# A change to a kernel

A Trainium2 kernel in raw Bass. Each change is traced through the code before it is run; then its result is given, and at the end why.

## The inputs

The reference program's inputs, by name, type and shape:

~~~text
x: float32 [1250, 512]
src: int32 [20000]
dst: int32 [20000]
edge_attr_4: float32 [20000, 4]
edge_attr_8: float32 [20000, 8]
L0_gnn_Wq: float32 [512, 512]
L0_gnn_Wk: float32 [512, 512]
L0_gnn_Wv: float32 [512, 512]
L0_gnn_Wo: float32 [512, 512]
L0_gnn_ln1_g: float32 [512]
L0_gnn_ln1_b: float32 [512]
L0_gnn_ln2_g: float32 [512]
L0_gnn_ln2_b: float32 [512]
L0_gnn_W1: float32 [512, 256]
L0_gnn_b1: float32 [256]
L0_gnn_W2: float32 [256, 512]
L0_gnn_b2: float32 [512]
L0_ffn_gate_w: float32 [8, 512]
L0_ffn_gate_b: float32 [8]
L0_ffn_w1: float32 [8, 512, 2048]
L0_ffn_b1: float32 [8, 2048]
L0_ffn_w2: float32 [8, 2048, 512]
L0_ffn_b2: float32 [8, 512]
L1_gnn_W_up0: float32 [128, 128]
L1_gnn_W_up1: float32 [128, 128]
L1_gnn_W_mlp1: float32 [8, 64]
L1_gnn_W_mlp2: float32 [64, 64]
L1_gnn_W_mlp3: float32 [64, 64]
L1_gnn_W_mlp4: float32 [64, 512]
L1_gnn_W_out0: float32 [256, 128]
L1_gnn_W_out1: float32 [256, 128]
L1_ffn_Wr_sp: float32 [512, 8]
L1_ffn_br_sp: float32 [8]
L1_ffn_Wr_fq: float32 [512, 8]
L1_ffn_br_fq: float32 [8]
L1_ffn_Ws1: float32 [512, 256]
L1_ffn_bs1: float32 [256]
L1_ffn_Ws2: float32 [256, 512]
L1_ffn_bs2: float32 [512]
L1_ffn_W1_sp: float32 [8, 512, 256]
L1_ffn_b1_sp: float32 [8, 256]
L1_ffn_W2_sp: float32 [8, 256, 512]
L1_ffn_b2_sp: float32 [8, 512]
L1_ffn_W1_fq: float32 [8, 512, 256]
L1_ffn_b1_fq: float32 [8, 256]
L1_ffn_W2_fq: float32 [8, 256, 512]
L1_ffn_b2_fq: float32 [8, 512]
~~~

## The kernel

This version passes the check below. Parts that the changes do not touch are left out, as marked.

~~~python
import math
from contextlib import ExitStack
import concourse.bass as bass
from concourse import mybir
F32 = mybir.dt.float32
F16 = mybir.dt.float16
F32R = mybir.dt.float32r
I32 = mybir.dt.int32
U32 = mybir.dt.uint32
ALU = mybir.AluOpType
ACT = mybir.ActivationFunctionType
X_AXIS = mybir.AxisListType.X
NODES, DIM, EDGES = 1250, 512, 20000
P = 125
TILES = NODES // P
KC = DIM // 128
HEADS, DK = 8, 64
LANES, EPP = 128, 2
HALFB, BLOCKS, REGIONS, REGION, CRING = 64, 2 * TILES, 4, 1024, 8
EMAIN = EDGES // LANES
ETAIL = EDGES - EMAIN * LANES
ECOLS = EMAIN + 1
FILLS = 4
BATCH = 16
GROUP = LANES * EPP
GROUPS = (EDGES + BLOCKS * (GROUP - 1)) // GROUP
GROUPS += GROUPS % 2
ETILES = GROUPS * EPP
SLOTS = ETILES * LANES
QUADS = -(-GROUPS // 4)
EHID = 64
ECHUNKS = -(-ETILES // 8)
REC = 16
EPS = 1e-5
CHUNKS = [(0, 512), (512, 512), (1024, NODES - 1024)]
# ... lines 36 to 41 stand in the diff
FF1 = 256
TT1 = (NODES + EXPERTS * (LANES - 1)) // LANES
TT1 += TT1 % 2
ROWS1 = TT1 * LANES
BANKS = ("sp", "fq")
SILU_2MOM = 1.679177
MUL = 128
class Chain:
    def __init__(self, engine, done):
        self.engine, self.done, self.n = engine, done, 0
    def __call__(self, instruction):
        instruction.then_inc(self.done, 1)
        self.n += 1
        self.engine.wait_ge(self.done, self.n)
def gnn_moe_gnn_moe(nc, I, out):
    top = ExitStack()
    used = {}
    def fresh(name):
        used[name] = used.get(name, 0) + 1
        return name if used[name] == 1 else f"{name}_{used[name]}"
    def tile_in(stack):
        return lambda name, shape, dt=F32: stack.enter_context(nc.sbuf_tensor(fresh(name), shape, dt))
    def bank_in(stack):
        return lambda name, shape, dt=F32: stack.enter_context(nc.psum_tensor(fresh(name), shape, dt))
    finished = []
    def sems_in(stack):
        def allocate(*names):
            handles = [nc.alloc_semaphore(name=fresh(n)) for n in names]
            stack.callback(finished.extend, handles)
            return handles
        return allocate
# ... lines 73 to 84 left out
    xin0 = dram("xin0", (EXPERTS * ROWS0 + 2 * NODES, DIM))
# ... lines 86 to 88 left out
    with top:
        sb = tile_in(top)
        X = sb("X", [P, TILES, DIM])
        FT = sb("FT", [128, KC, NODES])
        ident = sb("ident", [128, 128])
        ones = sb("ones", [128, 128])
        before = sb("before", [128, 128])
        earlier = sb("earlier", [128, 128])
        zeros = sb("zeros", [128, DIM])
# ... lines 98 to 102 left out
        def front(KT, V):
            with ExitStack() as st:
# ... lines 105 to 111 left out
                stats_done, root_done, applied, turned, turned_moved = sems_in(st)(
# ... lines 113 to 121 left out
                ge, oh, cum, again = (sb("ge", [LANES, BLOCKS + 1, ECOLS], F16), sb("oh", [LANES, BLOCKS, ECOLS], F16),
                                      sb("cum", [LANES, BLOCKS, ECOLS], F16), sb("again", [LANES, BLOCKS, ECOLS], F16))
                tmp = sb("tmp", [LANES, BLOCKS, ECOLS])
                rows, base, grp = sb("rows", [LANES, BLOCKS]), sb("base", [LANES, BLOCKS]), sb("grp", [LANES, BLOCKS])
# ... lines 126 to 133 left out
                W = [sb(f"Wqkv{i}", [128, KC, DIM]) for i in range(3)]
# ... lines 135 to 143 left out
                with nc.Block() as block:
# ... lines 145 to 171 left out
                    def _(pool):
# ... lines 173 to 185 left out
                        nc.gpsimd.affine_select(out=before[:], in_=before[:], compare_op=ALU.is_ge, fill=1.0,
                                                base=0, pattern=[[-1, 128]], channel_multiplier=1)
                        nc.gpsimd.affine_select(out=ident[:], in_=ident[:], compare_op=ALU.not_equal, fill=1.0,
                                                base=0, pattern=[[-1, 128]], channel_multiplier=1)
                        nc.gpsimd.affine_select(out=earlier[:], in_=earlier[:], compare_op=ALU.is_ge, fill=1.0,
                                                base=0, pattern=[[1, 128]], channel_multiplier=-1).then_inc(consts, 1)
# ... lines 192 to 347 left out
        def layer_norm(src, dst, gain=None, shift=None, add_to=None, turned_to=None, chunks=None, pool_work=None):
# ... lines 349 to 400 left out
        def turning(stack, src, dst, chunks, ready=None):
            chunks = chunks or [lambda t, k=k: src[:, t, 128 * k:128 * (k + 1)] for k in range(KC)]
            ps = bank_in(stack)("ps", [128, 4, 512])
            turned, moved = sems_in(stack)("turned", "moved")
# ... lines 405 to 547 left out
                S = sb("S", [P, 2, NODES])
# ... lines 549 to 626 left out
                        def step(r, par, h, earlier, after):
                            i = 2 * r + par
                            n = HEADS * i + h
                            if after >= 2:
                                pe.wait_ge(masked, n + 2)
                                ahead = (HEADS * par + h + 2) // HEADS
                                scores(ahead % 2, (h + 2) % HEADS, r + 1 + ahead // 2)
                            if earlier >= 2:
                                if h % 2 == 0:
                                    pe.wait_ge(copied, 2 * n)
                                if h == 2:
                                    pe.wait_ge(normed, i + 1)
                                values(par if h >= 2 else 1 - par, (h // 2 - 1) % PAIRS, h % 2)
                                if h == 1:
                                    spread_inverse(1 - par, i)
                            if after >= 1:
                                pe.wait_ge(copied, 2 * (n + 1))
                                pe.wait_ge(probs_ready, n + 2)
                                turn((h + 1) % HEADS)
# ... lines 646 to 688 left out
                        def step(r, par, h, earlier, after):
                            i = 2 * r + par
                            n = HEADS * i + h
                            if after >= 2:
                                dve.wait_ge(turned, 2 * (n + 1))
                                ahead = (HEADS * par + h + 2) // HEADS
                                mask(n + 2, ahead % 2, (h + 2) % HEADS, r + 1 + ahead // 2)
                            if h == 1 and earlier >= 2:
                                normalise(i - 1, 1 - par)
                            if after >= 1:
                                if earlier >= 3:
                                    dve.wait_ge(valued, pairs_before(r, par, h))
                                copy(n + 1, h + 1)
                            if h == 3 and i + 1 < TILES:
                                deepen(i + 1)
                            if h == HEADS - 1:
                                dve.wait_ge(probs_ready, n + 1)
                                nc.vector.reciprocal(rz[:], z[:, par, :]).then_inc(inverse, 1)
                                nc.vector.tensor_scalar(has[:], mx[:, par, h:h + 1], 1e20, None, ALU.is_lt).then_inc(inverse, 1)
                                dve.wait_ge(inverse, 3 * i + 2)
                                nc.vector.tensor_scalar(rz_wide[:], rz[:].unsqueeze(2).to_broadcast([P, HEADS, DK]),
                                                        has[:], None, ALU.mult).then_inc(inverse, 1)
# ... lines 711 to 733 left out
                        def step(r, par, h, earlier, after):
                            n = 2 * HEADS * r + HEADS * par + h
                            if h == 1 and earlier >= 2:
                                lift(2 * r + par - 1, 1 - par)
                            if after >= 2:
                                ahead = (HEADS * par + h + 2) // HEADS
                                exp(n + 2, ahead % 2, (h + 2) % HEADS)
                            if after >= 1:
                                if earlier >= 3:
                                    act.wait_ge(valued, pairs_before(r, par, h))
                                copy(n + 1, h + 1)
# ... lines 745 to 1016 left out
        def node_major_product(srcT, weights, k_chunks, dst, bias=None, add=None, pool_work=None):
            with ExitStack() as st:
                sb, pb = tile_in(st), bank_in(st)
                loaded, done, moved = sems_in(st)("w_loaded", "product_done", "product_moved")
                W = sb("Wnm", [128, k_chunks, DIM])
# ... lines 1022 to 1054 left out
        def feature_major_layer(srcT, weights, bias, dstT, m_chunks, function, sync_work=None, pool_work=None):
            with ExitStack() as st:
                sb, pb = tile_in(st), bank_in(st)
                loaded, turned, bias_ready, done, moved = sems_in(st)(
                    "w_loaded", "bias_turned", "bias_ready", "product_done", "product_moved")
                W = sb("Wfm", [128, KC, m_chunks * 128])
# ... lines 1061 to 1094 left out
        def gate(srcT, weights, weights_are_rows, bias, probs, best, bestI):
# ... lines 1096 to 1098 left out
            with ExitStack() as st:
                sb, pb = tile_in(st), bank_in(st)
                loaded, turned, w_ready, done, logits_in, exped, steps = sems_in(st)(
                    "w_loaded", "w_turned", "w_ready", "logits_done", "logits_in", "exped", "gate_steps")
                W = sb("Wg", [128, KC, per_tile])
# ... lines 1104 to 1108 left out
                with nc.Block() as block:
                    @block.sync
                    def _(sp):
                        for s in range(sets):
                            own = slice(EXPERTS * s, EXPERTS * (s + 1))
                            if weights_are_rows:
                                sp.dma_start(Wraw[:], weights[s]).then_inc(loaded, 16)
                            else:
                                sp.dma_start(W[:, :, own], weights[s].rearrange("(k p) n -> p k n", p=128)).then_inc(loaded, 16)
                            sp.dma_start(biasB[:, own], row(bias[s]).broadcast_to([P, EXPERTS])).then_inc(loaded, 16)
                    @block.tensor
                    def _(pe):
                        pe.wait_ge(loaded, 32 * sets)
                        if weights_are_rows:
# ... lines 1123 to 1125 left out
                            last.then_inc(turned, 1)
# ... lines 1127 to 1133 left out
                    def _(act):
                        if weights_are_rows:
                            act.wait_ge(turned, 1)
                            nc.scalar.activation(W[:], ps[:, 1, 0:KC * EXPERTS].rearrange("p (k e) -> p k e", k=KC),
                                                 ACT.Copy).then_inc(w_ready, 1)
# ... lines 1139 to 1141 left out
                    def _(dve):
                        step = Chain(dve, steps)
                        dve.wait_ge(loaded, 32 * sets)
                        dve.wait_ge(done, 1)
                        step(nc.vector.tensor_tensor(lg[:].rearrange("p (t s) e -> p t (s e)", s=sets),
                                                     ps[:P, 0, 0:TILES * per_tile].rearrange("p (t e) -> p t e", t=TILES),
                                                     biasB[:].unsqueeze(1).to_broadcast([P, TILES, per_tile]), ALU.add))
                        step(nc.vector.tensor_reduce(mx[:], lg[:], X_AXIS, ALU.max))
                        nc.vector.tensor_tensor(lg[:], lg[:], mx[:].unsqueeze(2).to_broadcast(wide),
                                                ALU.subtract).then_inc(logits_in, 1)
                        dve.wait_ge(exped, 1)
                        step(nc.vector.tensor_reduce(zs[:], probs[:], X_AXIS, ALU.add))
                        step(nc.vector.reciprocal(zs[:], zs[:]))
                        step(nc.vector.tensor_tensor(probs[:], probs[:], zs[:].unsqueeze(2).to_broadcast(wide), ALU.mult))
                        for n in range(n_rows):
                            best_of = nc.vector.max(best[:, n, :], probs[:, n, :])
                        step(best_of)
                        for n in range(n_rows):
                            index_of = nc.vector.max_index(bestI[:, n, :], best[:, n, :], probs[:, n, :])
                        step(index_of)
# ... lines 1162 to 1168 stand in the diff
                nc.gpsimd.memset(W2b[:], 0.0)
                nc.gpsimd.memset(W3b[:], 0.0).then_inc(blank, 1)
# ... lines 1171 to 1189 stand in the diff
                r, rest = divmod(step, 8)
                stage, x = divmod(rest, 2)
                batch = 2 * r + x
                cols = 64 * min(8, ETILES - 8 * batch)
                return r, stage, x, batch, cols
            def on_pe(pe, step):
                r, stage, x, batch, cols = where(step)
                if batch >= ECHUNKS:
                    return
                if step == 0:
                    pe.wait_ge(loaded, all_loaded)
# ... lines 1201 to 1212 stand in the diff
                r, stage, x, batch, cols = where(step)
                if batch >= ECHUNKS:
# ... lines 1215 to 1221 stand in the diff
                    dst = (h1[:, x, 0:cols], h2[:, x, 0:cols], h3[:, batch % 4, 0:cols])[stage - 1]
                    nc.scalar.activation(dst, banks[x][:, 0:cols], ACT.Silu, scale=scales[stage - 1]).then_inc(out[x], 1)
            def store(sp, batch):
                cols = 64 * min(8, ETILES - 8 * batch)
                sp.wait_ge(out[batch % 2], 4 * (batch // 2) + 4)
                sp.dma_start(h3_dram[:, 512 * batch:512 * batch + cols], h3[:, batch % 4, 0:cols]).then_inc(stored[batch % 4], 16)
            def all_stored(sp):
# ... lines 1229 to 1279 stand in the diff
                            step(nc.vector.tensor_tensor(oh[:, c], e8, idxF[:, :, c:c + 1].to_broadcast(wide), ALU.is_equal))
                        step(nc.vector.tensor_tensor(routed[:], oh[:, 0], oh[:, 1], ALU.add))
                        step(nc.vector.tensor_scalar(routed[:], routed[:], -1.0, None, ALU.add))
                        step(nc.vector.tensor_tensor(w8[:], oh[:, 0], best[:, :, 0:1].to_broadcast(wide), ALU.mult))
                        step(nc.vector.tensor_tensor(tmp[:], oh[:, 1], best[:, :, 1:2].to_broadcast(wide), ALU.mult))
# ... lines 1285 to 1327 stand in the diff
                            nc.tensor.transpose(ps[:EXPERTS, 0, 128 * t:128 * t + P], w8[:, t, :], ident[:P, :P])
                        for c in range(2):
                            if c == 1:
                                pe.wait_ge(first_out, 1)
# ... lines 1332 to 1370 stand in the diff
            for r in starts:
                m = min(128, target.shape[0] - r)
                sp.dma_start(target[r:r + m, :], zeros[:m, :]).then_inc(zeroed, 16)
            return 16 * len(starts)
        def row_scatter(stack, src, slots, choices, target):
            (sent,) = sems_in(stack)("rows_sent")
            def program(pool):
                for t in range(TILES):
                    for c in range(choices):
                        pool.indirect_dma_start(
                            out=target, out_offset=bass.IndirectOffsetOnAxis(ap=slots[:, t, c:c + 1], axis=0),
                            in_=src[:, t, :], in_offset=None).then_inc(sent, 16)
                pool.wait_ge(sent, 16 * TILES * choices)
            return program
# ... lines 1385 to 1395 stand in the diff
                x_loaded = sems_in(st)("x_loaded0", "x_loaded1")
# ... lines 1397 to 1409 stand in the diff
                flat = FT[:].rearrange("p k n -> p (k n)")
                xT, yT = (flat[:, KC * ROWS0 * i:KC * ROWS0 * (i + 1)].rearrange("p (k n) -> p k n", k=KC) for i in range(2))
                hid = sb("hid", [128, MC0, ROWS0])
                hid_ps, y_ps, turn_ps = pb("hid_ps", [128, 4, 512]), pb("y_ps", [128, 2, 512]), pb("turn_ps", [128, 2, 512])
                with nc.Block() as block:
                    def load_rows(sp, e, b):
                        rows = xin0[bass.ds(e * ROWS0, ROWS0), :].rearrange("(c p) d -> p c d", p=HALF0)
                        sp.dma_start(xe[b][:], rows).then_inc(x_loaded[b], 16)
                    def load_first(sp, e, b):
                        sp.dma_start(W1[b][:], I["L0_ffn_w1"][bass.ds(e, 1)].rearrange("a (k p) n -> p (a k) n", p=128)
                                     ).then_inc(w1_loaded[b], 16)
                    def load_second(sp, e, b):
                        sp.dma_start(W2[b][:], I["L0_ffn_w2"][bass.ds(e, 1)].rearrange("a (m p) n -> p (a m) n", p=128)
# ... lines 1423 to 1430 stand in the diff
                        load_second(sp, 1, 1)
                        with sp.Fori(0, EXPERTS // 2 - 1) as r:
                            for b in range(2):
                                sp.wait_ge(hid_done, MC0 * (2 * r + b + 1))
                                sp.sem_inc(tick, 1)
                                load_rows(sp, 2 * r + 2 + b, b)
                                load_first(sp, 2 * r + 2 + b, b)
                                sp.wait_ge(y_done, KC * (2 * r + b + 1))
                                sp.sem_inc(tick, 1)
                                load_second(sp, 2 * r + 2 + b, b)
                    @block.gpsimd
                    def _(pool):
                        with pool.Fori(0, EXPERTS // 2) as r:
                            for b in range(2):
                                pool.wait_ge(back_moved, 2 * (2 * r + b + 1) + 2)
                                pool.sem_inc(tick, 1)
                                rows = yout0[bass.ds((2 * r + b) * ROWS0, ROWS0), :].rearrange("(c p) d -> p c d", p=HALF0)
                                pool.dma_start(rows, ye[b][:]).then_inc(stored[b], 16)
                                pool.wait_ge(stored[b], 16 * (r + 1))
                                pool.sem_inc(y_free, 1)
                    @block.tensor
                    def _(pe):
                        pe.wait_ge(b_loaded, 32)
                        nc.tensor.transpose(y_ps[:, 0, 0:EXPERTS * MC0], b1raw[:], ident[:])
                        nc.tensor.transpose(y_ps[:, 1, 0:EXPERTS * KC], b2raw[:], ident[:EXPERTS * KC, :EXPERTS * KC]
                                            ).then_inc(b_turned, 1)
                        pe.wait_ge(b_ready, 2)
                        pe.sem_inc(back_moved, 2)
                        def turn(r, b):
                            e = 2 * r + b
                            pe.wait_ge(x_loaded[b], 16 * (r + 1))
                            for c in range(2):
# ... lines 1463 to 1467 left out
                                last.then_inc(x_turned, 1)
                        def back(e, x_tiles):
                            pe.wait_ge(y_moved, KC * (e + 1))
                            pe.wait_ge(x_moved, x_tiles)
                            for c in range(2):
# ... lines 1473 to 1475 left out
                                last.then_inc(back_done, 1)
                        def expert(r, b, is_first, is_last):
                            e = 2 * r + b
                            pe.wait_ge(w1_loaded[b], 16 * (r + 1))
                            pe.wait_ge(x_moved, 2 * (e + 1))
                            for m in range(MC0):
                                if m == 2 and not is_first:
                                    back(e - 1, 2 * (e + 1))
                                if m >= 4:
                                    pe.wait_ge(hid_moved, MC0 * e + m - 3)
# ... lines 1486 to 1488 left out
                                last.then_inc(hid_done, 1)
                            if not is_last:
                                turn(r + b, 1 - b)
                            pe.wait_ge(w2_loaded[b], 16 * (r + 1))
# ... lines 1493 to 1512 left out
                    def _(act):
# ... lines 1514 to 1517 left out
                        def rows_in(e):
# ... lines 1519 to 1548 left out
        def combine(picks, result=None):
            with ExitStack() as st:
                sb = tile_in(st)
                RING = 4
# ... lines 1553 to 1556 left out
                with nc.Block() as block:
# ... lines 1558 to 1565 left out
                    def _(pool):
                        for n, (t, source, slots, _) in enumerate(jobs):
                            if n >= RING:
                                pool.wait_ge(added, n - RING + 1)
                            pool.indirect_dma_start(
                                out=got[:, n % RING, :], out_offset=None, in_=source,
                                in_offset=bass.IndirectOffsetOnAxis(ap=slots(t), axis=0)).then_inc(arrived[n % RING], 16)
# ... lines 1573 to 1580 left out
        def mix_up(xT):
            with ExitStack() as st:
                sb, pb = tile_in(st), bank_in(st)
                loaded, done, moved, stored = sems_in(st)("w_loaded", "mixed", "mixed_moved", "mixed_stored")
                W = sb("Wup", [128, 2, MUL])
                rows = sb("rows", [P, TILES, DIM])
# ... lines 1587 to 1612 left out
        def messages(MSG):
            BATCH = 8
            FULL, REST = ETILES // BATCH, ETILES % BATCH
            OHY = 4
            with ExitStack() as st:
                sb, pb = tile_in(st), bank_in(st)
                RECS = sb("RECS", [128, ETILES, REC])
# ... lines 1620 to 1631 left out
                rows = sb("rows", [128, BATCH, DIM])
                lane = sb("lane", [128, HALFB])
                oh, ohy = sb("oh", [128, 2, BATCH, HALFB]), sb("ohy", [128, OHY, 4, HALFB])
# ... lines 1635 to 1845 left out
        def place_nodes(chosen, slots, expertI, sync_work=None):
            with ExitStack() as st:
                sb, pb = tile_in(st), bank_in(st)
                steps, oh_ready, totals = sems_in(st)("place_steps", "one_hots_ready", "totals_ready")
                wide = [P, TILES, EXPERTS]
                idxF = sb("idxF", [P, TILES])
                oh, before_me = sb("oh", wide), sb("before_me", wide)
                n, grp, gI, start = (sb("n", [P, EXPERTS]), sb("grp", [P, EXPERTS]), sb("gI", [P, EXPERTS], I32),
                                     sb("start", [P, EXPERTS]))
                slotF, ef = sb("slotF", [P, TILES]), sb("ef", [P, TT1])
# ... lines 1856 to 1904 left out
        def experts1(expertI, first):
            RING, STORES = 6, 3
            FC = FF1 // 128
            N = 2 * TT1
            with ExitStack() as st:
# ... lines 1910 to 1912 left out
                rows_in = sems_in(st)(*[f"rows_in{u}" for u in range(RING)])
                stored = sems_in(st)(*[f"rows_stored{u}" for u in range(STORES)])
                x_turned, x_moved, hid_done, hid_biased, hid_ready, hid_turned, hid_moved, y_done, y_moved = sems_in(st)(
# ... lines 1916 to 1926 left out
                with nc.Block() as block:
# ... lines 1928 to 1931 left out
                    def _(sp):
                        for n in range(N):
# ... lines 1934 to 1937 left out
                            rows = slice((n % TT1) * LANES, (n % TT1 + 1) * LANES)
# ... lines 1939 to 1946 left out
                    def _(pool):
                        for n in range(N):
                            rows = slice((n % TT1) * LANES, (n % TT1 + 1) * LANES)
# ... lines 1950 to 1954 left out
                    def _(pe):
# ... lines 1956 to 1963 left out
                        def up(n):
                            W, _, loaded = resident[n // TT1]
# ... lines 1966 to 1984 left out
                        def down(n):
                            W = resident[n // TT1][1]
# ... lines 1987 to 2006 left out
                    def _(act):
                        def x_back(n):
                            act.wait_ge(x_turned, n + 1)
                            if n >= 2:
                                act.wait_ge(hid_done, n - 1)
                            nc.scalar.activation(xT[:, n % 2, :, :], turn_ps[:, n % 2, :].rearrange("p (k n) -> p k n", k=KC),
                                                 ACT.Copy).then_inc(x_moved, 1)
                        x_back(0)
                        for s in range(N + 1):
                            if s + 1 < N:
                                x_back(s + 1)
                            if s >= 1:
                                act.wait_ge(hid_turned, s)
                                if s >= 3:
                                    act.wait_ge(y_done, s - 2)
                                nc.scalar.activation(hidT[:, (s - 1) % 2], back_ps[:, (s - 1) % 2, 0:FF1].rearrange(
                                    "p (m n) -> p m n", m=FC), ACT.Copy).then_inc(hid_moved, 1)
# ... lines 2024 to 2027 left out
                    def _(dve):
                        for s in range(N + 2):
                            if s < N:
                                dve.wait_ge(hid_done, s + 1)
# ... lines 2032 to 2035 left out
                            if s >= 2:
                                n = s - 2
                                dve.wait_ge(y_done, n + 1)
                                if n >= STORES:
                                    dve.wait_ge(stored[n % STORES], 16 * (n // STORES))
                                nc.vector.tensor_tensor(ye[n % STORES], y_ps[:, n % 2, :], b2B[n % RING][:], ALU.add
                                                        ).then_inc(y_moved, 1)
        whole_x = I["x"].rearrange("(t p) d -> p t d", p=P)
        with ExitStack() as attention:
            sb1 = tile_in(attention)
            KT, V = sb1("KT", [128, HEADS, NODES], F32R), sb1("V", [P, TILES, DIM])
            front(KT, V)
            LA = sb1("LA", [P, TILES, NODES])
            count_edges(LA)
            attend(KT, V, LA, FT)
        with ExitStack() as moe:
            sb1 = tile_in(moe)
            best, bestI = sb1("best", [P, TILES, 8]), sb1("bestI", [P, TILES, 8], U32)
            weight = sb1("weight", [P, TILES, 2])
            slot_in, slot_out = sb1("slot_in", [P, TILES, 2], I32), sb1("slot_out", [P, TILES, 2], I32)
            weights_of_first, load_first_weights = first_weights(moe)
            with ExitStack() as routing:
                sb2 = tile_in(routing)
# ... lines 2059 to 2066 stand in the diff
        with ExitStack() as graph:
            sb1 = tile_in(graph)
            with ExitStack() as up:
                sb2 = tile_in(up)
                N, NT = sb2("N", [P, TILES, DIM]), FT
                layer_norm(X, N, turned_to=NT, chunks=[lambda t: N[:, t, 0:MUL]] + [lambda t, m=m: N[:, t, MUL + m:DIM:3] for m in range(3)])
                mix_up(NT)
            MSG = sb1("MSG", [128, BLOCKS, DIM])
            messages(MSG)
            mix_out(MSG)
        with ExitStack() as ffn:
            sb1 = tile_in(ffn)
            best = sb1("best", [P, 2 * TILES, 8])
            first_bank, load_first_bank = bank_weights(ffn, BANKS[0])
            slots, experts = [], []
            for b in range(2):
                slots.append(sb1(f"slots{b}", [P, TILES, 1], I32))
                experts.append(sb1(f"expertI{b}", [P, TT1], I32))
            with ExitStack() as routing:
                sb2 = tile_in(routing)
                N, NT, hT = sb2("N", [P, TILES, DIM]), FT, sb2("hT", [128, 2, NODES])
                probs, bestI = sb2("probs", [P, 2 * TILES, EXPERTS]), sb2("bestI", [P, 2 * TILES, 8], U32)
                layer_norm(X, N, turned_to=NT)
# ... lines 2090 to 2120 left out
~~~

## The check

Each version is built for the chip and then run in the instruction-level simulator with its race detector on. The run must end, and the outputs must be finite and agree with the reference within bounds. A version can fail by a data race, a semaphore race, a deadlock, NaN or inf, wrong values, a read of memory that it has not written, or a refusal by the build. The simulator fills memory that was never written with NaN and refuses most reads of bytes that still belong to an earlier tile.

## Change 1, to the kernel above

~~~diff
--- before.py
+++ after.py
@@ -36,6 +36,7 @@
 EXPERTS = 8
 CAP0 = int(1.2 * NODES / EXPERTS)
 ROWS0 = CAP0 + 1
+SPLIT = 32
 HALF0 = ROWS0 // 2
 HID0 = 2048
 MC0 = HID0 // 128
@@ -1162,7 +1163,7 @@
         def edge_inputs(stack):
             sb = tile_in(stack)
             RECS = sb("RECS_mlp", [128, ETILES, REC])
-            W1b, W2b, W3b = sb("W1b", [2 * REC, 128]), sb("W2b", [128, 128]), sb("W3b", [128, 128])
+            W1b, W2b, W3b = sb("W1b", [128, 128]), sb("W2b", [128, 128]), sb("W3b", [128, 128])
             blank, loaded = sems_in(stack)("mlp_blank", "mlp_loaded")
             def clear(pool):
                 nc.gpsimd.memset(W1b[:], 0.0)
@@ -1171,19 +1172,21 @@
             def load(sp):
                 sp.dma_start(RECS[:], rec_dram.rearrange("(p c) w -> p c w", p=128)).then_inc(loaded, 16)
                 sp.wait_ge(blank, 1)
+                for tile in range(8):
+                    half = tile % 2
+                    sp.dma_start(W1b[REC * tile + 8:REC * (tile + 1), EHID * half:EHID * (half + 1)], I["L1_gnn_W_mlp1"]).then_inc(loaded, 16)
                 for half in range(2):
                     mine = slice(EHID * half, EHID * (half + 1))
-                    sp.dma_start(W1b[REC * half + 8:REC * (half + 1), mine], I["L1_gnn_W_mlp1"]).then_inc(loaded, 16)
                     sp.dma_start(W2b[mine, mine], I["L1_gnn_W_mlp2"]).then_inc(loaded, 16)
                     sp.dma_start(W3b[mine, mine], I["L1_gnn_W_mlp3"]).then_inc(loaded, 16)
-            return (RECS, (W1b, W2b, W3b), loaded, 16 * 7), load, clear
+            return (RECS, (W1b, W2b, W3b), loaded, 16 * 13), load, clear
         def edge_layers(stack, inputs, banks):
             RECS, W, loaded, all_loaded = inputs
             sb = tile_in(stack)
             done = sems_in(stack)("layer_done0", "layer_done1")
             out = sems_in(stack)("layer_out0", "layer_out1")
             stored = sems_in(stack)(*[f"hidden_stored{b}" for b in range(4)])
-            fT, h1, h2 = sb("fTe", [2 * REC, 2, 512]), sb("h1e", [128, 2, 512]), sb("h2e", [128, 2, 512])
+            fT, h1, h2 = sb("fTe", [128, 2, 128]), sb("h1e", [128, 2, 512]), sb("h2e", [128, 2, 512])
             h3 = sb("h3e", [128, 4, 512])
             scales = (1 / math.sqrt(8), SILU_2MOM / math.sqrt(EHID), SILU_2MOM / math.sqrt(EHID))
             def where(step):
@@ -1201,12 +1204,16 @@
                 if 4 * r + stage > 0:
                     pe.wait_ge(out[x], 4 * r + stage)
                 if stage == 0:
+                    tiles = cols // 64
+                    last = nc.tensor.transpose(banks[x][0:REC * tiles, 0:128],
+                                               RECS[:, 8 * batch:8 * batch + tiles, :].rearrange("p t w -> p (t w)"), ident[:])
+                elif stage == 1:
                     for j in range(cols // 128):
-                        last = nc.tensor.transpose(banks[x][:2 * REC, 128 * j:128 * (j + 1)],
-                                                   RECS[:, 8 * batch + 2 * j:8 * batch + 2 * j + 2, :].rearrange("p t w -> p (t w)"),
-                                                   ident[:])
+                        pair = slice(2 * REC * j, 2 * REC * (j + 1))
+                        last = nc.tensor.matmul(banks[x][:, 128 * j:128 * (j + 1)], W[0][pair, :], fT[pair, x, :], start=True, stop=True,
+                                                tile_position=(2 * REC * j, 0))
                 else:
-                    src = (fT, h1, h2)[stage - 1]
+                    src = (h1, h2)[stage - 2]
                     last = nc.tensor.matmul(banks[x][:, 0:cols], W[stage - 1][:], src[:, x, 0:cols], start=True, stop=True)
                 last.then_inc(done[x], 1)
             def on_act(act, step):
@@ -1215,7 +1222,8 @@
                     return
                 act.wait_ge(done[x], 4 * r + stage + 1)
                 if stage == 0:
-                    nc.scalar.activation(fT[:, x, 0:cols], banks[x][:2 * REC, 0:cols], ACT.Copy).then_inc(out[x], 1)
+                    used = REC * cols // 64
+                    nc.scalar.activation(fT[0:used, x, :], banks[x][0:used, 0:128], ACT.Copy).then_inc(out[x], 1)
                 else:
                     if stage == 3 and batch >= 4:
                         act.wait_ge(stored[batch % 4], 16 * (batch // 4))
@@ -1229,51 +1237,70 @@
                 for b in range(4):
                     sp.wait_ge(stored[b], 16 * len(range(b, ECHUNKS, 4)))
             return on_pe, on_act, store, all_stored
-        def place_choices(best, bestI, weight, slot_in, slot_out, sync_work, pool_work, edges):
-            SPLIT = 32
+        def place_choices(N, best, bestI, weight, slot_in, slot_out, sync_work, edges):
             with ExitStack() as st:
                 sb, pb = tile_in(st), bank_in(st)
-                steps, numbered, w8_ready, turned, first_out, rows_in, compared, ranked = sems_in(st)(
-                    "place_steps", "nodes_numbered", "w8_ready", "turned", "first_out", "rows_in", "compared", "ranked")
-                zeroed, upper_in, lower_in = sems_in(st)("zeroed", "upper_in", "lower_in")
+                steps, numbered, w8_ready, turned, first_out, second_out, compared, ranked = sems_in(st)(
+                    "place_steps", "nodes_numbered", "w8_ready", "turned", "first_out", "second_out", "compared", "ranked")
+                upper_in, lower_in, unit_in, rows_in, owned, own_ready, bases_ready, slot_steps, sent = sems_in(st)(
+                    "upper_in", "lower_in", "unit_in", "rows_in", "owned", "own_ready", "bases_ready", "slot_steps", "rows_sent")
                 idxF = sb("idxF", [P, TILES, 2])
                 oh = sb("oh", [P, 2, TILES, EXPERTS])
                 w8, tmp, routed = (sb("w8", [P, TILES, EXPERTS]), sb("tmp", [P, TILES, EXPERTS]),
                                    sb("routed", [P, TILES, EXPERTS]))
                 w8T = sb("w8T", [SPLIT + EXPERTS, NODES], F32R)
                 ohT = sb("ohT", [SPLIT + EXPERTS, 2, NODES], F32R)
+                unit = sb("unit", [SPLIT + EXPERTS, EXPERTS], F32R)
+                (zeroed,) = sems_in(st)("zeroed")
                 junk, same = sb("junk", [P, NODES]), sb("same", [P, P])
                 own = sb("own", [P, TILES, 2])
                 parts = sb("parts", [P, TILES, 2, 3])
                 rank, keep = sb("rank", [P, TILES, 2]), sb("keep", [P, TILES, 2])
-                slotF, node, nodeF = (sb("slotF", [P, TILES, 2]), sb("node", [P, TILES, 2], I32),
-                                      sb("nodeF", [P, TILES, 2]))
+                base, node, nodeF = (sb("base", [P, TILES, 2]), sb("node", [P, TILES, 2], I32),
+                                     sb("nodeF", [P, TILES, 2]))
+                place, kept = sb("place", [P, TILES, 2]), sb("kept", [P, TILES, 2])
                 ps = pb("ps", [128, 2, 2048])
                 wide = [P, TILES, EXPERTS]
-                (slots_ready,) = sems_in(st)("slots_ready")
+                OWN = 1280
                 layer_pe, layer_act, store_hidden, all_stored = edge_layers(st, edges, [ps[:, x, 1536:2048] for x in range(2)])
                 LAYERS = 8 * -(-ECHUNKS // 2)
+                FIRST, SECOND = 8, 24
                 with nc.Block() as block:
                     @block.sync
                     def _(sp):
+                        sync_work(sp)
                         for b in range(ECHUNKS):
                             store_hidden(sp, b)
-                            if b == 7:
-                                sync_work(sp)
                         all_stored(sp)
                     @block.gpsimd
                     def _(pool):
+                        step = Chain(pool, slot_steps)
+                        column = zeros[:SPLIT + EXPERTS, 0:1]
+                        nc.gpsimd.tensor_copy(unit[:], column.to_broadcast([SPLIT + EXPERTS, EXPERTS]))
+                        nc.gpsimd.tensor_copy(w8T[:], column.to_broadcast([SPLIT + EXPERTS, NODES])).then_inc(zeroed, 1)
+                        nc.gpsimd.tensor_copy(ohT[:], column.unsqueeze(2).to_broadcast([SPLIT + EXPERTS, 2, NODES])).then_inc(zeroed, 1)
                         nc.gpsimd.iota(node[:], pattern=[[P, TILES], [NODES, 2]], base=EXPERTS * ROWS0,
                                        channel_multiplier=1).then_inc(numbered, 1)
-                        pool.wait_ge(slots_ready, 1)
-                        pool_work(pool)
+                        pool.wait_ge(bases_ready, 1)
+                        for t in range(TILES):
+                            pool.wait_ge(ranked, 2 * (t + 1))
+                            mine = place[:, t, :]
+                            step(nc.gpsimd.tensor_tensor(mine, parts[:, t, :, 0], parts[:, t, :, 1], ALU.add))
+                            step(nc.gpsimd.tensor_tensor(mine, mine, parts[:, t, :, 2], ALU.add))
+                            step(nc.gpsimd.tensor_scalar(kept[:, t, :], mine, CAP0 - 0.5, None, ALU.is_lt))
+                            step(nc.gpsimd.tensor_tensor(mine, mine, base[:, t, :], ALU.add))
+                            step(nc.gpsimd.tensor_tensor(mine, mine, kept[:, t, :], ALU.mult))
+                            step(nc.gpsimd.tensor_tensor(mine, mine, nodeF[:, t, :], ALU.add))
+                            step(nc.gpsimd.tensor_copy(slot_in[:, t, :], mine))
+                            for c in range(2):
+                                pool.indirect_dma_start(
+                                    out=xin0, out_offset=bass.IndirectOffsetOnAxis(ap=slot_in[:, t, c:c + 1], axis=0),
+                                    in_=N[:, t, :], in_offset=None).then_inc(sent, 16)
+                        pool.wait_ge(sent, 16 * 2 * TILES)
                     @block.vector
                     def _(dve):
                         step = Chain(dve, steps)
                         step(nc.vector.memset(parts[:], 0.0))
-                        nc.vector.tensor_copy(w8T[:], zeros[:SPLIT + EXPERTS, 0:1].to_broadcast([SPLIT + EXPERTS, NODES]))
-                        nc.vector.tensor_copy(ohT[:], zeros[:SPLIT + EXPERTS, 0:1].unsqueeze(2).to_broadcast([SPLIT + EXPERTS, 2, NODES])
-                                              ).then_inc(zeroed, 1)
                         step(nc.vector.tensor_copy(idxF[:], bestI[:, :, 0:2]))
                         e8 = count[:P, 0:EXPERTS].unsqueeze(1).to_broadcast(wide)
                         for c in range(2):
@@ -1285,43 +1312,52 @@
                         step(nc.vector.tensor_tensor(w8[:], w8[:], tmp[:], ALU.add))
                         step(nc.vector.tensor_tensor(w8[:], w8[:], routed[:], ALU.add))
                         dve.sem_inc(w8_ready, 1)
+                        dve.wait_ge(zeroed, 1)
+                        for first in (0, SPLIT):
+                            rows = slice(first, first + EXPERTS)
+                            nc.vector.tensor_copy(unit[rows, :], ident[rows, rows]).then_inc(unit_in, 1)
                         dve.wait_ge(numbered, 1)
                         step(nc.vector.tensor_copy(nodeF[:], node[:]))
+                        step(nc.vector.scalar_tensor_tensor(out=base[:], in0=idxF[:], scalar=float(ROWS0), in1=nodeF[:],
+                                                            op0=ALU.mult, op1=ALU.subtract))
+                        dve.sem_inc(bases_ready, 1)
                         dve.wait_ge(upper_in, 1)
                         nc.vector.tensor_tensor(w8T[SPLIT:SPLIT + EXPERTS, :].rearrange("e (t n) -> e t n", n=P),
                                                 ps[:EXPERTS, 0, 0:128 * TILES].rearrange("e (t n) -> e t n", n=128)[:, :, 0:P],
                                                 w8T[0:EXPERTS, :].bitcast(F32).rearrange("e (t n) -> e t n", n=P), ALU.subtract
                                                 ).then_inc(lower_in, 1)
+                        for c, copied in enumerate((first_out, second_out)):
+                            dve.wait_ge(copied, 1)
+                            nc.vector.tensor_copy(ohT[SPLIT:SPLIT + EXPERTS, c, :], ohT[0:EXPERTS, c, :]).then_inc(rows_in, 1)
+                        dve.wait_ge(owned, 1)
+                        own8 = ps[:P, 1, OWN:OWN + EXPERTS * TILES].rearrange("p (t e) -> p t e", e=EXPERTS)
+                        for c in range(2):
+                            step(nc.vector.tensor_tensor(tmp[:], own8, oh[:, c], ALU.mult))
+                            step(nc.vector.tensor_reduce(own[:, :, c], tmp[:], X_AXIS, ALU.add))
+                        dve.sem_inc(own_ready, 1)
                         for n in range(2 * TILES):
                             t, c = n // 2, n % 2
                             mine = own[:, t, c:c + 1]
-                            dve.wait_ge(ranked, n + 1)
+                            dve.wait_ge(compared, n + 1)
                             full = ps[:P, n % 2, 0:NODES]
-                            step(nc.vector.tensor_tensor(same[:], full[:, P * t:P * (t + 1)], ident[:P, :P], ALU.mult))
-                            step(nc.vector.tensor_reduce(mine, same[:], X_AXIS, ALU.add))
                             if t > 0:
-                                step(nc.vector.tensor_scalar(junk[:, 0:P * t], full[:, 0:P * t], mine, None, ALU.is_ge, ALU.add,
-                                                             accum_out=parts[:, t, c, 0:1]))
-                            step(nc.vector.tensor_scalar(junk[:, 0:NODES - P * t], full[:, P * t:NODES], mine, None,
-                                                         ALU.is_gt, ALU.add, accum_out=parts[:, t, c, 1:2]))
-                            step(nc.vector.scalar_tensor_tensor(out=same[:], in0=full[:, P * t:P * (t + 1)], scalar=mine,
-                                                                in1=earlier[:P, :P], op0=ALU.is_equal, op1=ALU.mult))
-                            dve.sem_inc(compared, 1)
-                            step(nc.vector.tensor_reduce(parts[:, t, c, 2:3], same[:], X_AXIS, ALU.add))
+                                nc.vector.tensor_scalar(junk[:, 0:P * t], full[:, 0:P * t], mine, None, ALU.is_ge, ALU.add,
+                                                        accum_out=parts[:, t, c, 0:1])
+                            nc.vector.tensor_scalar(junk[:, P * t:NODES], full[:, P * t:NODES], mine, None,
+                                                    ALU.is_gt, ALU.add, accum_out=parts[:, t, c, 1:2])
+                            nc.vector.scalar_tensor_tensor(out=same[:], in0=full[:, P * t:P * (t + 1)], scalar=mine,
+                                                           in1=earlier[:P, :P], op0=ALU.is_equal, op1=ALU.mult,
+                                                           accum_out=parts[:, t, c, 2:3]).then_inc(ranked, 1)
+                        dve.wait_ge(ranked, 2 * TILES)
                         step(nc.vector.tensor_reduce(rank[:], parts[:], X_AXIS, ALU.add))
                         step(nc.vector.tensor_scalar(keep[:], rank[:], CAP0 - 0.5, None, ALU.is_lt))
-                        step(nc.vector.scalar_tensor_tensor(out=slotF[:], in0=idxF[:], scalar=float(ROWS0), in1=rank[:],
+                        step(nc.vector.scalar_tensor_tensor(out=rank[:], in0=idxF[:], scalar=float(ROWS0), in1=rank[:],
                                                             op0=ALU.mult, op1=ALU.add))
-                        step(nc.vector.tensor_tensor(slotF[:], slotF[:], keep[:], ALU.mult))
-                        step(nc.vector.tensor_copy(slot_out[:], slotF[:]))
+                        step(nc.vector.tensor_tensor(slot_out[:], rank[:], keep[:], ALU.mult))
                         step(nc.vector.tensor_tensor(weight[:], best[:, :, 0:2], keep[:], ALU.mult))
-                        step(nc.vector.tensor_scalar(keep[:], keep[:], -1.0, 1.0, ALU.mult, ALU.add))
-                        step(nc.vector.tensor_tensor(keep[:], keep[:], nodeF[:], ALU.mult))
-                        step(nc.vector.tensor_tensor(slot_in[:], slotF[:], keep[:], ALU.add))
-                        dve.sem_inc(slots_ready, 1)
                     @block.tensor
                     def _(pe):
-                        for step in range(0, 8):
+                        for step in range(0, FIRST):
                             layer_pe(pe, step)
                         pe.wait_ge(w8_ready, 1)
                         for t in range(TILES):
@@ -1332,39 +1368,45 @@
                             for t in range(TILES):
                                 last = nc.tensor.transpose(ps[:EXPERTS, 1, 128 * t:128 * t + P], oh[:, c, t, :], ident[:P, :P])
                             last.then_inc(turned, 1)
-                        for step in range(8, 16):
+                        for step in range(FIRST, SECOND):
                             layer_pe(pe, step)
-                        pe.wait_ge(rows_in, 1)
+                        pe.wait_ge(unit_in, 2)
                         pe.wait_ge(lower_in, 1)
+                        pe.wait_ge(second_out, 1)
+                        for t in range(TILES):
+                            last = nc.tensor.matmul(ps[:P, 1, OWN + EXPERTS * t:OWN + EXPERTS * (t + 1)], w8T[:, P * t:P * (t + 1)],
+                                                    unit[:], start=True, stop=True)
+                        last.then_inc(owned, 1)
+                        pe.wait_ge(rows_in, 2)
                         for n in range(2 * TILES):
                             t, c = n // 2, n % 2
+                            if n == 1:
+                                pe.wait_ge(own_ready, 1)
                             if n >= 2:
-                                pe.wait_ge(compared, n - 1)
+                                pe.wait_ge(ranked, n - 1)
                             for c0, cn in CHUNKS:
                                 last = nc.tensor.matmul(ps[:P, n % 2, c0:c0 + cn], ohT[:, c, P * t:P * (t + 1)],
                                                         w8T[:, c0:c0 + cn], start=True, stop=True)
-                            last.then_inc(ranked, 1)
-                            for step in range(16 + 3 * n, 16 + 3 * (n + 1)):
+                            last.then_inc(compared, 1)
+                            for step in range(SECOND + 3 * n, SECOND + 3 * (n + 1)):
                                 layer_pe(pe, step)
-                        for step in range(16 + 6 * TILES, LAYERS):
+                        for step in range(SECOND + 6 * TILES, LAYERS):
                             layer_pe(pe, step)
                     @block.scalar
                     def _(act):
-                        for step in range(0, 8):
+                        for step in range(0, FIRST):
                             layer_act(act, step)
                         act.wait_ge(turned, 1)
                         def row_of_tiles(bank):
                             return ps[:EXPERTS, bank, 0:128 * TILES].rearrange("e (t n) -> e t n", n=128)[:, :, 0:P]
                         def by_tile(rows):
                             return rows.rearrange("e (t n) -> e t n", n=P)
-                        act.wait_ge(zeroed, 1)
+                        act.wait_ge(zeroed, 2)
                         nc.scalar.activation(by_tile(w8T[0:EXPERTS, :]), row_of_tiles(0), ACT.Copy).then_inc(upper_in, 1)
-                        nc.scalar.activation(by_tile(ohT[0:EXPERTS, 0, :]), row_of_tiles(1), ACT.Copy)
-                        nc.scalar.activation(by_tile(ohT[SPLIT:SPLIT + EXPERTS, 0, :]), row_of_tiles(1), ACT.Copy).then_inc(first_out, 1)
+                        nc.scalar.activation(by_tile(ohT[0:EXPERTS, 0, :]), row_of_tiles(1), ACT.Copy).then_inc(first_out, 1)
                         act.wait_ge(turned, 2)
-                        nc.scalar.activation(by_tile(ohT[0:EXPERTS, 1, :]), row_of_tiles(1), ACT.Copy)
-                        nc.scalar.activation(by_tile(ohT[SPLIT:SPLIT + EXPERTS, 1, :]), row_of_tiles(1), ACT.Copy).then_inc(rows_in, 1)
-                        for step in range(8, LAYERS):
+                        nc.scalar.activation(by_tile(ohT[0:EXPERTS, 1, :]), row_of_tiles(1), ACT.Copy).then_inc(second_out, 1)
+                        for step in range(FIRST, LAYERS):
                             layer_act(act, step)
         def fill_zeros(sp, target, zeroed):
             starts = range(0, target.shape[0], 128)
@@ -1385,11 +1427,14 @@
         def first_weights(stack):
             sb = tile_in(stack)
             W1, W2 = sb("W1_0", [128, KC, HID0]), sb("W2_0", [128, MC0, DIM])
-            w1_loaded, w2_loaded = sems_in(stack)("w1_loaded0", "w2_loaded0")
+            w1_loaded, w2_loaded, b_loaded = sems_in(stack)("w1_loaded0", "w2_loaded0", "b_loaded")
+            b1raw, b2raw = sb("b1raw", [EXPERTS * MC0, 128]), sb("b2raw", [EXPERTS * KC, 128])
             def load(sp):
+                sp.dma_start(b1raw[:], I["L0_ffn_b1"].rearrange("e (m p) -> (e m) p", p=128)).then_inc(b_loaded, 16)
+                sp.dma_start(b2raw[:], I["L0_ffn_b2"].rearrange("e (m p) -> (e m) p", p=128)).then_inc(b_loaded, 16)
                 sp.dma_start(W1[:], I["L0_ffn_w1"][0].rearrange("(k p) n -> p k n", p=128)).then_inc(w1_loaded, 16)
                 sp.dma_start(W2[:], I["L0_ffn_w2"][0].rearrange("(m p) n -> p m n", p=128)).then_inc(w2_loaded, 16)
-            return (W1, W2, w1_loaded, w2_loaded), load
+            return (W1, W2, w1_loaded, w2_loaded, b1raw, b2raw, b_loaded), load
         def experts0(first):
             with ExitStack() as st:
                 sb, pb = tile_in(st), bank_in(st)
@@ -1397,13 +1442,13 @@
                 w1_loaded = [first[2], *sems_in(st)("w1_loaded1")]
                 w2_loaded = [first[3], *sems_in(st)("w2_loaded1")]
                 stored = sems_in(st)("stored0", "stored1")
-                (b_loaded, b_turned, b_ready, x_turned, x_moved, hid_done, hid_moved, y_done, y_moved, back_done,
+                (b_turned, b_ready, x_turned, x_moved, hid_done, hid_moved, y_done, y_moved, back_done,
                  back_moved, y_free, tick) = sems_in(st)(
-                    "b_loaded", "b_turned", "b_ready", "x_turned", "x_moved", "hid_done", "hid_moved", "y_done",
+                    "b_turned", "b_ready", "x_turned", "x_moved", "hid_done", "hid_moved", "y_done",
                     "y_moved", "back_done", "back_moved", "y_free", "tick")
                 W1 = [first[0], sb("W1_1", [128, KC, HID0])]
                 W2 = [first[1], sb("W2_1", [128, MC0, DIM])]
-                b1raw, b2raw = sb("b1raw", [EXPERTS * MC0, 128]), sb("b2raw", [EXPERTS * KC, 128])
+                b1raw, b2raw, b_loaded = first[4:]
                 b1T, b2T = sb("b1T", [128, EXPERTS * MC0]), sb("b2T", [128, EXPERTS * KC])
                 xe = [sb(f"xe{i}", [HALF0, 2, DIM]) for i in range(2)]
                 ye = [sb(f"ye{i}", [HALF0, 2, DIM]) for i in range(2)]
@@ -1423,8 +1468,6 @@
                                      ).then_inc(w2_loaded[b], 16)
                     @block.sync
                     def _(sp):
-                        sp.dma_start(b1raw[:], I["L0_ffn_b1"].rearrange("e (m p) -> (e m) p", p=128)).then_inc(b_loaded, 16)
-                        sp.dma_start(b2raw[:], I["L0_ffn_b2"].rearrange("e (m p) -> (e m) p", p=128)).then_inc(b_loaded, 16)
                         for b in range(2):
                             load_rows(sp, b, b)
                         load_first(sp, 1, 1)
@@ -2059,8 +2102,7 @@
                 N, probs = sb2("N", [P, TILES, DIM]), sb2("probs", [P, TILES, EXPERTS])
                 edges, load_edges, clear_edges = edge_inputs(routing)
                 dense(N, probs, best, bestI, load_edges, clear_edges)
-                to_experts = row_scatter(routing, N, slot_in, 2, xin0)
-                place_choices(best, bestI, weight, slot_in, slot_out, load_first_weights, to_experts, edges)
+                place_choices(N, best, bestI, weight, slot_in, slot_out, load_first_weights, edges)
             experts0(weights_of_first)
             combine([(yout0, lambda t, c=c: slot_out[:, t, c:c + 1], lambda t, c=c: weight[:, t, c:c + 1]) for c in range(2)])
         recycle()
~~~

### Trace

1. Hunks in order.
 - `SPLIT = 32` becomes global.
 - `edge_inputs`: `W1b` grows to [128, 128], eight loads fill it, the total becomes `16 * 13`.
 - `edge_layers`: `fT` becomes [128, 2, 128]; stage 0 is one transpose; stage 1 is up to four K=32 matmuls with `tile_position`.
 - `place_choices` takes `N`. Zeroing moves to Pool; `unit`, `base`, `place`, `kept` are added; `own` comes from a matmul at `OWN = 1280`; the scatter moves inside; semaphores are renamed.
 - `first_weights` takes `b1raw`, `b2raw`, `b_loaded`; `experts0` receives them; the call changes.

2. Edge constants. `GROUPS` = (20000 + 20·255)//256 = 98, so `ETILES` = 196, `ECHUNKS` = 25, `LAYERS` = 104. Batches 0 to 23 have cols 512 and tiles 8; batch 24 has cols 256 and tiles 4. `loaded` receives 1 + 8 + 4 = 13 DMAs, or 208, which equals `16 * 13`.

3. Does the new weight layout match the transpose? Stage 0 puts tile t, word w on row 16t + w. `W1b[REC * tile + 8:REC * (tile + 1), ...]` puts tile 0's weights on rows 8:16, columns 0:64, and tile 7's on rows 120:128, columns 64:128. Pair j = 3 uses rows 96:128 in both operands, and its output lands in columns 384:512, as tiles 6 and 7 did before. The memset clears the remaining weights, and `sp.wait_ge(blank, 1)` precedes the loads. For batch 24, `used` = 16·256//64 = 64 rows are copied and only pairs 0 and 1 are read. No stale row enters.

4. Do the four row-tiled matmuls collide? Starts 0, 32, 64, 96 match `tile_position`. All four write `banks[x]`, one 2 KiB bank, on all 128 partitions, in disjoint columns. The Trainium skill's PSUM page warns that TensorE writes from different row tiles into one bank × quadrant can collide on silicon. No semaphore stands between the four matmuls. The same engine issues them, and the TensorE page states that matmuls complete in program order, but that does not exclude simultaneous access. Data values are unaffected by order: columns are disjoint and each is `start=True, stop=True`. Whether the simulator counts this as a bank conflict is not shown; the risk remains open.

5. Zeroing. Pool writes `unit`, then `w8T` (zeroed 1), then `ohT` (zeroed 2). DVE waits for 1 before writing `unit`. Could `unit` be unfinished? Each Q7 core finishes its share before the next instruction, and completion needs all eight cores, so the `w8T` increment covers `unit`. ACT waits for 2 before rows 0:8 of either tile. DVE's rows 32:40 wait on `upper_in`, `first_out` and `second_out`, which follow it. Each Pool operand is in SBUF.

6. The own matmul. PE waits `unit_in` 2, `lower_in` 1, `second_out` 1. It reads all 40 rows of `w8T`: 0:8 from ACT, 8:32 zeros, 32:40 from DVE. `unit` has identity at 0:8 and 32:40, because `ident[rows, rows]` is a diagonal block. The sum is upper + lower with other terms zero, the same two terms that the comparison product adds, so equality with the diagonal is kept. Columns 1280:1360 lie in the third bank of half 1, whose one-hot data ACT has finished reading by `second_out`.

7. Comparison loop. For n = 0 PE waits `rows_in` 2; half 0 is free by `lower_in`. For n = 1 it waits `own_ready`, so DVE has left bank 1024:1536 of half 1. For n = 2 it waits `ranked` 1, given by the last reader of half 0 in trip 0; for n = 19, `ranked` 18, given by trip 17. Layer matmuls use columns 1536:2048, separate banks. DVE needs `compared` n + 1, given before those layers; no cycle.

8. Do the missing Chain waits in DVE's loop break a read? `mine` comes from `own`, settled by Chain before. Outputs go to `junk`, `same` and `parts`; none is read inside the loop. `junk` splits at P·t without overlap within a trip: 0:125 and 125:1250 at t = 1. Trip n + 1 overwrites the scratch of trip n with no semaphore between, a write-after-write on one strict-FIFO engine of bytes nobody reads. That hazard is write after write only; the read-after-write warning for VectorE does not apply. `dve.wait_ge(ranked, 2 * TILES)` guards the final reduction, and the last instruction of each trip follows the trip's other accumulators in the FIFO.

9. Pool placement. For t = 0 Pool waits `ranked` 2, for t = 5, 12, for t = 9, 20; all six `parts` values of that t are written, with `parts[:, 0, :, 0]` zero from the memset. `base` and `nodeF` are ordered by `bases_ready`. Value: (rank + 151·e − node)·kept + node, which gives 151·e + rank or node. The largest integer is below 2^24. Every dependent Pool step waits, including the I32 copy before the scatter. Twenty DMAs give 320, matching `16 * 2 * TILES`; only the total is awaited.

10. Final vectors. `slot_out` = (151·e + rank)·keep and `weight` = best·keep, as before. In-place `rank` is elementwise at one address, and each step waits.

11. Progress. PE runs steps 0:8, the transposes, 8:24, own, then 24 + 3n up to 84, then 84:104; ACT runs 0:8, three copies, then 8:104. PE's wait on `first_out` is met before ACT enters step 8. `sync_work(sp)` only issues loads, so `stored` for h3 still advances.

12. Moved biases. `b_loaded` gets 32 from the loads in the earlier block, and PE still waits for 32 in `experts0` before reading. `fT` shrinks by 3072 bytes, more than the small additions and the two 512-byte bias rows.

13. The rows, sums, waits and addresses all close. The riskiest new accesses are the four row-tiled writes to one bank, where disjoint columns and single-engine program order protect the values but not silicon timing, and the uncovered scratch rewrites. `step(nc.vector.tensor_reduce(own[:, :, c], tmp[:], X_AXIS, ALU.add))` with the `own_ready` wait closes the riskiest ordered reuse. The forecast is a pass, with a bank conflict as the main alternative.

Verdict before the run: it passes the check (chance of passing: 64 in 100).

### Result

The version failed with a data race.

~~~text
PsumBankConflict: PSUM bank conflict (core 0): PE WRITE(ps_3) and the earlier PE WRITE(ps_3) both use PSUM bank 3, partitions 0-31, and nothing orders them: the earlier instruction is PE instruction #2958 and engine PE is only synchronized with PE instructions through #2956. PSUM collision: two Tensor Engine matmuls from different row tiles (stationary operands at SBUF partitions 0 and 32, tiling mode 32x128) write the same PSUM bank quadrant (partitions 0-127 and 0-127) without ordering. The PE array runs different row tiles of one tiling mode concurrently; on trn2 this is NRT error 1004 (PSUM_COLLISION) at 4 or more fp32 columns per matmul and silently wrong sums at 1-2 columns.
Prior Instruction I-6299 :  PE Matmult wait:S[layer_out0]>=1 out=[dt.float32@ps_3_set+1536:[[4096, 128], [1, 128]]] in=[dt.float32@fTe_set:[[256, 32], [1, 128]], dt.float32@W1b_set:[[128, 32], [1, 128]]] start_tensor_calc=True stop_tensor_calc=True tile_size=(32, 128) tile_position=(0, 0) 
Current Instruction I-6300 :  PE Matmult out=[dt.float32@ps_3_set+1664:[[4096, 128], [1, 128]]] in=[dt.float32@fTe_set+8192:[[256, 32], [1, 128]], dt.float32@W1b_set+4096:[[128, 32], [1, 128]]] start_tensor_calc=True stop_tensor_calc=True tile_size=(32, 128) tile_position=(32, 0) 
~~~

## Trying a fix

Step 4 found this: stage 1's matmuls at tile positions (0, 0) and (32, 0), I-6299 and I-6300, write columns 1536 and 1664 of `ps_3`, bank 3, unordered. Each row tile must wait for its predecessor's completion; `done[x]` can count that without another semaphore.

~~~diff
--- before.py
+++ after.py
@@ -1211,4 +1211,7 @@
                     for j in range(cols // 128):
                         pair = slice(2 * REC * j, 2 * REC * (j + 1))
+                        if j > 0:
+                            last.then_inc(done[x], 1)
+                            pe.wait_ge(done[x], 7 * r + 1 + j)
                         last = nc.tensor.matmul(banks[x][:, 128 * j:128 * (j + 1)], W[0][pair, :], fT[pair, x, :], start=True, stop=True,
                                                 tile_position=(2 * REC * j, 0))
@@ -1221,5 +1224,5 @@
                 if batch >= ECHUNKS:
                     return
-                act.wait_ge(done[x], 4 * r + stage + 1)
+                act.wait_ge(done[x], 7 * r + stage + 1 + (cols // 128 - 1) * (stage > 0))
                 if stage == 0:
                     used = REC * cols // 64
~~~

Every row tile now follows the completed write before it. A full batch adds 7 to `done[x]`: 1, 4, 1 and 1. Batch 24 starts at 84 and its stages end at 85, 87, 88 and 89, as ACT's formula gives. No storage or semaphore is added. The main risk is a fault hidden until now, such as the unsynchronised scratch rewrites in the ranking loop; the counts themselves close, so a pass is moderately likely. Chance of passing: 70 in 100.

The patched version failed with a data race.

~~~text
RaceCondition: Single-core race (core 0)
WRITE(junk) without proper synchronization with prior op WRITE(junk) which is DVE instruction #1026, but this WRITE is only synchronized with DVE instructions through #1025.
Prior Instruction I-6205 : DVE TensorScalarPtr wait:S[compared]>=1 out=[dt.float32@junk_set:[[1250, 125], [1, 1250]], dt.float32@parts_set+1:[[60, 125], [1, 1]]] in=[dt.float32@ps_3_set:[[4096, 125], [1, 1250]], dt.float32@own_set:[[20, 125], [1, 1]]] op0=AluOpType.is_gt reverse0=False op1=AluOpType.add reverse1=False apply_transpose=False is_tensor_scalar_addr=False is_scalar_tensor_tensor=False is_tensor_tensor_scan=False negate_second_output=False 
[cut]
~~~

### A second try, on top of the first

The run shows that the bank conflict is gone and that a fault it hid now shows. The prior write, I-6205, waits for `compared` 1, so it is trip n = 0's `ALU.is_gt` `tensor_scalar`, DVE instruction #1026, over all 1250 columns of `junk`. A later write of `junk`, whose line is cut, is ordered only through #1025; by the code it is likely trip n = 1's, as `compared` 2 comes from PE and orders no DVE write. The change removed the `step(...)` calls that stood around these writes. Trip 0's last instruction is #1027 by count and raises `ranked` to 1. Each later trip has to wait for `ranked` n before rewriting its scratch. One wait at the head of the trip also covers the same slip on `same`; within a trip, the writes to `junk` and `parts` are disjoint.

~~~diff
--- before.py
+++ after.py
@@ -1342,4 +1342,6 @@
                             t, c = n // 2, n % 2
                             mine = own[:, t, c:c + 1]
+                            if n > 0:
+                                dve.wait_ge(ranked, n)
                             dve.wait_ge(compared, n + 1)
                             full = ps[:P, n % 2, 0:NODES]
~~~

Each trip gives `ranked` one increment, from its last DVE instruction, so trip n waits for exactly the n given before it and cannot block itself. That covers the preceding writes of `junk` and `same`. Pool and PE see the same counts, and no tile or semaphore is added. What remains is a later fault not yet reached, in Pool's placement chain or in values compared against the separately computed `own`; that keeps the chance below certainty. Chance of passing: 77 in 100.

The patched version passed the check.

The run confirms that the chained `done[x]` counts and the `ranked` wait let the check pass; the patched version was not run on a chip. The patch cures the bank collision and orders the scratch rewrites. It gives up the concurrency of the four row tiles, and each ranking trip on DVE now waits for the one before it to complete. "Each row tile must wait" is too strong: a bank of its own would also separate a row tile's writes. "Each later trip has to wait" is too strong in the same way: scratch of its own would also separate a trip's writes. Nor is it exact that `compared` 2 "orders no DVE write": PE gives it after `own_ready`, so it orders DVE's writes before the ranking loop, but not those of trip 0.

## Why change 1 failed

The Trainium skill's PSUM page decides the first fault: different row tiles must not write one bank × quadrant at the same time, and software must order them. Disjoint columns do not help. Before the change each stage ran from row 0, with no `tile_position`, so no second row tile existed. A chip would be harmed: the page measured error 1004 at 4 or more columns per matmul, and each matmul here writes 128.

The second fault has its own rule: the check wants a wait or an explicit drain between two DVE writes of the same bytes, even on one queue and even if nobody reads them. Before the change every writer of `junk` and `same` went through the `Chain`, which waited for it. Afterwards trips n and n + 1 had only `compared` between them, and PE gives that count, `compared` n + 2, after `ranked` n at most, which covers the trips up to n - 1 and not trip n. Since no instruction reads `junk` or `same` any more, a chip's outputs would not depend on the order of these writes. The `ranked` wait in DVE's loop therefore satisfies the check and changes no result.

The trace in hindsight. Step 4 went wrong after finding the very pair. It cited the collision warning, then left it open behind "Data values are unaffected by order" and "Whether the simulator counts this as a bank conflict is not shown". Neither closes it. The page states its rule by bank and quadrant, not by address, and in-order completion does not stop row tiles from running concurrently. The printed `tile_position`, 32-row slices and shared `banks[x]` met every condition on every schedule, so the fault was certain from the first stage 1. Step 13 then let "single-engine program order" outweigh a measured collision.

Step 8 also found its pair, "a write-after-write on one strict-FIFO engine of bytes nobody reads", and dismissed it. The run after the first try refused exactly that. Being right that no value depends on the rewrite does not answer a race detector, and the removed `step(...)` calls had been the only order between the scratch writes of neighbouring trips. Step 13 listed "the uncovered scratch rewrites" as a risk, yet named only a bank conflict as the main alternative.

Steps 9 and 10 write 151 for `ROWS0`; the code gives int(187.5) + 1 = 188, which leaves their conclusions as they were. The counts in steps 2 and 12 hold, and the patched version's pass bears out the waits of steps 6 and 7.

To carry over. When a change splits a matmul into row tiles with `tile_position`, list the bank and quadrants each tile writes; two row tiles of one tiling mode in one bank × quadrant with nothing ordering them are a collision, even on disjoint columns and one queue. When it drops waits from a loop, check the scratch that each trip rewrites as well as the data that is read.
